# A change to a kernel

A Trainium2 kernel in raw Bass. Each change is traced through the code before it is run; then its result is given, and at the end why.

## The inputs

The reference program's inputs, by name, type and shape:

~~~text
x: float32 [8, 512, 256]
ctx_768: float32 [8, 512, 192]
L0_attn_W_Q: float32 [256, 16, 64]
L0_attn_W_K: float32 [256, 8, 64]
L0_attn_W_V: float32 [256, 8, 64]
L0_attn_W_out: float32 [64, 16, 256]
L0_attn_b_out: float32 [256]
L0_xattn_Wq: float32 [256, 512]
L0_xattn_Wk: float32 [192, 512]
L0_xattn_Wv: float32 [192, 512]
L0_xattn_Wout: float32 [512, 256]
L0_xattn_bout: float32 [256]
L0_ffn_sim_matrix: float32 [256, 16]
L0_ffn_gates: float32 [16]
L0_ffn_q_proj: float32 [16, 256, 64]
L0_ffn_k_proj: float32 [16, 256, 64]
L0_ffn_v_proj: float32 [16, 256, 64]
L0_ffn_o_proj: float32 [16, 64, 256]
L1_attn_Wg: float32 [256, 256]
L1_attn_bg: float32 [256]
L1_attn_Wv: float32 [256, 256]
L1_attn_bv: float32 [256]
L1_attn_Wo: float32 [256, 256]
L1_attn_bo: float32 [256]
L1_xattn_Wq: float32 [256, 256]
L1_xattn_bq: float32 [256]
L1_xattn_Wk: float32 [192, 256]
L1_xattn_bk: float32 [256]
L1_xattn_Wv: float32 [192, 256]
L1_xattn_bv: float32 [256]
L1_xattn_W1: float32 [256, 512]
L1_xattn_b1: float32 [512]
L1_xattn_W2: float32 [512, 256]
L1_xattn_b2: float32 [256]
L1_ffn_gate_w: float32 [8, 256]
L1_ffn_W1: float32 [8, 384, 256]
L1_ffn_W2: float32 [8, 256, 192]
L1_ffn_Ws1: float32 [768, 256]
L1_ffn_Ws2: float32 [256, 384]
~~~

## The kernel

This version passes the check below. Parts that the changes do not touch are left out, as marked.

~~~python
import math
from contextlib import ExitStack
import concourse.bass as bass
from concourse import mybir
F32 = mybir.dt.float32
BF16 = mybir.dt.bfloat16
U32 = mybir.dt.uint32
ALU = mybir.AluOpType
ACT = mybir.ActivationFunctionType
AX = mybir.AxisListType.X
P = 128
T = 512
D = 256
QT = T // P
KT = D // P
LN_EPS = 1e-5
S_BANKS, P_SLOTS = 3, 5
T_LAG, PV_LAG = 3, 4
def at(b, per, k):
    return b * per + max(k, 0)
# ... lines 21 to 60 left out
def pe_transpose_tokens(nc, pe, L, b, first):
# ... lines 62 to 64 left out
    for k in range(KT):
        pe.wait_ge(L.item_copied[k % 2], at(b, L.per[k % 2], 0))
        for t in range(QT):
            last = nc.tensor.transpose(L.J[k % 2][:, t * P:(t + 1) * P], L.tokens[:, t, k * P:(k + 1) * P], L.ident)
# ... lines 69 to 73 left out
        last = nc.tensor.matmul(out, w, x, start=(i == 0), stop=(i == len(parts) - 1))
# ... lines 75 to 83 left out
def affine_copy(nc, e, out, in_, scale, bias):
    if e == 0:
        return nc.scalar.activation(out, in_, ACT.Identity, bias=bias, scale=scale)
    return nc.vector.tensor_scalar(out, in_, scale, bias, ALU.mult, ALU.add)
def scale_copy(nc, e, out, in_, scale):
    if e == 0:
        return nc.scalar.activation(out, in_, ACT.Identity, scale=scale)
    return nc.vector.tensor_scalar(out, in_, scale, None, ALU.mult)
# ... lines 92 to 102 left out
def pool_bias(nc, pool, L, b, first):
    pool.wait_ge(L.residual_loaded, 16 * (b + 1))
    nc.gpsimd.tensor_tensor(L.residual, L.residual, L.bias, ALU.add).then_inc(L.residual_biased, 1)
def dve_add(nc, dve, L, b):
# ... lines 107 to 110 left out
    for t in range(QT):
        dve.wait_ge(L.y_ready, at(b, QT, t + 1))
        nc.vector.tensor_tensor(L.h[:, t, :], L.J[t % 2][:, 0:D], L.residual[:, t, :], ALU.add).then_inc(L.y_added, 1)
def dve_moments(nc, dve, L, b):
    for t in range(QT):
        dve.wait_ge(L.y_added, at(b, QT, t + 1))
        nc.vector.bn_stats(L.stats[:, t, :], L.h[:, t, :]).then_inc(L.stats_done, 1)
    for t in range(QT):
        dve.wait_ge(L.stats_done, at(b, QT, t + 1))
        apart(dve, L.passed["dve"])
        nc.vector.bn_aggr(L.moments[:, t, :], L.stats[:, t, :]).then_inc(L.aggr_done, 1)
    dve.wait_ge(L.aggr_done, at(b, QT, QT))
    nc.vector.tensor_scalar(L.var_eps, L.moments[:, :, 1], LN_EPS, None, ALU.add).then_inc(L.var_done, 1)
def dve_result(nc, dve, L, b):
    dve.wait_ge(L.rstd_done, b + 1)
    dve.wait_ge(L.stored, 16 * b)
    for t in range(QT):
        nc.vector.tensor_scalar(L.result[:, t, :], L.h[:, t, :], L.moments[:, t, 0:1], L.rstd[:, t:t + 1],
                                ALU.subtract, ALU.mult).then_inc(L.normed, 1)
# ... lines 130 to 137 left out
def pe_attention(nc, pe, A, b):
    U = QT * A.heads
    def scores(u):
        h, qt = divmod(u, QT)
        nk = unit_keys(A, u) * P
        S = A.S[u % S_BANKS]
        pe.wait_ge(A.exp_done, at(b, U, u - S_BANKS + 1))
        last = nc.tensor.matmul(S[:, 0:nk], A.query(h, qt), A.keys(h)[:, 0:nk], start=True, stop=not A.causal)
        if A.causal:
            last = nc.tensor.matmul(S[:, nk - P:nk], A.ident_bf, A.future, start=False, stop=True)
        last.then_inc(A.scores_ready, 1)
    def transposes(u):
        pe.wait_ge(A.probs_ready, at(b, U, u + 1))
        pe.wait_ge(A.probsT_copied, at(b, U, u - 1))
        for k in range(unit_keys(A, u)):
            last = nc.tensor.transpose(A.TB[u % 2][:, k * P:(k + 1) * P], A.probs[:, u % P_SLOTS, k * P:(k + 1) * P], A.ident)
        last.then_inc(A.probsT_ready, 1)
    def values(h):
        pe.wait_ge(A.probsT_copied, at(b, U, QT * h + QT))
        g, j = divmod(h, A.group)
        if j == 0:
            pe.wait_ge(A.z_copied, at(b, A.heads // A.group, g))
        for k in range(QT):
            c0 = k * P if A.causal else 0
            last = nc.tensor.matmul(A.Z[A.z_step * j:A.z_step * j + A.z_rows, c0:T], A.value(h, k), A.probsT[:, h % 2, k, c0:T],
# ... lines 163 to 171 left out
def act_attention(nc, act, A, b):
    U = QT * A.heads
    def copy_probsT(u):
        h, qt = divmod(u, QT)
# ... lines 176 to 178 left out
        nc.scalar.activation(A.probsT[:, h % 2, 0:n, qt * P:(qt + 1) * P],
                             A.TB[u % 2][:, 0:n * P].rearrange("p (k q) -> p k q", k=n), ACT.Copy).then_inc(A.probsT_copied, 1)
    def exps(u):
        nk = unit_keys(A, u) * P
        act.wait_ge(A.negmax_ready, at(b, U, u + 1))
        act.wait_ge(A.probsT_ready, at(b, U, u - P_SLOTS + 1))
        nc.scalar.activation(A.probs[:, u % P_SLOTS, 0:nk], A.S[u % S_BANKS][:, 0:nk], ACT.Exp,
# ... lines 186 to 191 left out
def dve_attention(nc, dve, A, b, norm_row=None):
    U = QT * A.heads
    def negmax(u):
        nk = unit_keys(A, u) * P
        dve.wait_ge(A.scores_ready, at(b, U, u + 1))
        nc.vector.tensor_reduce(A.negmax[:, u:u + 1], A.S[u % S_BANKS][:, 0:nk], AX, ALU.max, negate=True).then_inc(A.negmax_ready, 1)
# ... lines 198 to 200 left out
    def copy_z(g):
        dve.wait_ge(A.values_done, at(b, A.heads, (g + 1) * A.group))
        if A.z_bias is None:
            nc.vector.tensor_copy(A.zT[0:A.z_part, g, :], A.Z[0:A.z_part]).then_inc(A.z_copied, 1)
        else:
            nc.vector.tensor_scalar(A.zT[:, g, :], A.Z, A.z_bias[:, g:g + 1], None, ALU.add).then_inc(A.z_copied, 1)
# ... lines 207 to 218 left out
def pool_attention(nc, pool, A, b, norm_row=None):
    U = QT * A.heads
    for u in range(U):
        nk = unit_keys(A, u) * P
        pr = A.probs[:, u % P_SLOTS, 0:nk]
        pool.wait_ge(A.rinv_ready, at(b, U, u + 1))
        apart(pool, A.passed["pool"])
        nc.gpsimd.tensor_scalar(pr, pr, A.rinv[:, u:u + 1], 1.0, ALU.mult, ALU.mult).then_inc(A.probs_ready, 1)
# ... lines 227 to 230 left out
def build(nc, a, out, layers=(0, 1, 2, 3, 4, 5)):
    NB = a["x"].shape[0]
    ET = mybir.EngineType
    with ExitStack() as root:
        def sbt(name, shape, dt=F32):
            return root.enter_context(nc.sbuf_tensor(name, shape, dt))
        def psum(name):
            return root.enter_context(nc.psum_tensor(name, [P, T], F32))
# ... lines 239 to 246 left out
        xT = sbt("xT", [P, KT, T])
        small = sbt("small", [P, 64])
        banks = [psum(f"bank{i}") for i in range(8)]
        scratch = [nc.dram_tensor(f"tokens_after_{i}", [NB, T, D], F32).ap() for i in range(5)]
        ident = consts[:, 0:P]
# ... lines 252 to 261 left out
            def take(*shape):
                n = 1
                for s in shape:
                    n *= s
                v = buf[:, off[0]:off[0] + n]
                off[0] += n
                assert off[0] <= buf.shape[1], off[0]
                if len(shape) == 2:
                    v = v.rearrange("p (a b) -> p a b", a=shape[0])
                if len(shape) == 3:
                    v = v.rearrange("p (a b c) -> p a b c", a=shape[0], b=shape[1])
                return v
# ... lines 274 to 337 left out
        def common(l, per, bias):
# ... lines 339 to 347 left out
            L.tokens, L.residual, L.h, L.result, L.xT, L.J = tokens[:], residual[:], hbuf[:], result[:], xT[:], [banks[6][:], banks[7][:]]
            L.ident, L.ident_bf, L.future, L.minus_half, L.consts_loaded = ident, ident_bf, future, minus_half, consts_loaded
            L.stats = small[:, 0:24].rearrange("p (t s) -> p t s", t=QT)
# ... lines 351 to 361 left out
        def attention_of(L, take, heads, group, z_step, z_rows, causal, prefix=""):
# ... lines 363 to 365 left out
            L.probs_ready, L.probsT_ready, L.probsT_copied, L.values_done, L.z_copied, L.pads_zeroed = (
                L.sem(s) for s in ("probs_ready", "probsT_ready", "probsT_copied", "values_done", "z_copied", "pads_zeroed"))
            L.z_bias, L.z_part, L.heads, L.group, L.z_step, L.z_rows, L.causal = None, z_step * group, heads, group, z_step, z_rows, causal
            L.S, L.TB, L.Z = [banks[i][:] for i in range(S_BANKS)], [banks[3][:], banks[4][:]], banks[5][:]
            L.probs, L.probsT = take(P_SLOTS, T), take(2, QT, T)
            L.negmax, L.sums, L.rinv = take(U), take(U), take(U)
        def wide_attention(l, heads, kv_heads, causal, context):
            w = W[l]
            with nc.cleanup_on_exit():
# ... lines 375 to 380 left out
                L.qT, L.kz, L.v = take(qn, T), take(kv_heads, T), take(QT, 64 * kv_heads)
                L.zT = take(heads // 2, T)
                attention_of(L, take, heads, 2, 64, 64, causal)
                if context:
                    L.ctx_in = lambda b: a["ctxT"][bass.ds(b, 1)].rearrange("o (k p) t -> p (o k) t", p=96)
                    L.context = take(2, T)[0:96]
# ... lines 387 to 391 left out
                L.bias = bo.unsqueeze(1).broadcast_to([P, QT, D])
                def head_at(i):
                    c, j = divmod(i, 2)
                    kv = (c // 2) * 2 + j if not context else i
                    return c, kv
                L.query = lambda i, qt: L.qT[:, head_at(i)[0], qt * P:(qt + 1) * P]
# ... lines 398 to 474 left out
        def narrow_cross_attention(l):
            w = W[l]
            heads, d = 16, 16
            with nc.cleanup_on_exit():
                Q0, K0, V0 = 2, 4, 6
                n_items = 10
                L = common(l, [n_items // 2, n_items // 2], w["l1x_b2"].unsqueeze(1).broadcast_to([P, QT, D]))
                take = carve(arena)
                L.qT, L.kz, L.v = take(2, T), take(heads, T), take(QT, 32 * heads)
                L.zT, L.hT = take(4, T), take(4, T)
                attention_of(L, take, heads, 4, 32, 32, False)
                L.ctx_in = lambda b: a["ctxT"][bass.ds(b, 1)].rearrange("o (k p) t -> p (o k) t", p=96)
                L.context = take(2, T)[0:96]
# ... lines 488 to 491 left out
                L.query = lambda h, qt: L.qT[:, h // 8, qt * P:(qt + 1) * P]
# ... lines 493 to 495 left out
                with nc.Block() as block:
# ... lines 497 to 551 left out
                    def copy_hidden(eng, e, b):
                        for c in range(e, 4, 2):
# ... lines 554 to 556 left out
                            else:
                                last = nc.vector.tensor_scalar(L.hT[:, c, :], L.J[e], w["l1x_b1"][:, c:c + 1], 0.0, ALU.add, ALU.max)
# ... lines 559 to 589 left out
                    def _(pool):
# ... lines 591 to 593 left out
                        nc.gpsimd.tensor_scalar(bq_scaled, w["l1x_bq"], d ** -0.5, 1.0, ALU.mult, ALU.mult).then_inc(biases_made, 1)
                        for c in range(2):
                            nc.gpsimd.tensor_scalar(bk_masked[:, 8 * c:8 * c + 8], head_mask, w["l1x_bk"][:, c:c + 1], 1.0, ALU.mult, ALU.mult).then_inc(biases_made, 1)
# ... lines 597 to 600 left out
        def gated_experts(l):
            w = W[l]
            E, NC, NX = 8, 15, 12
            with nc.cleanup_on_exit():
# ... lines 605 to 607 left out
                L.acts, silu, scaled = take(NC, T), take(2, T), take(2, T)
                wT, logits, shifted, exps, scores, gates = take(T), take(QT, E), take(QT, E), take(QT, E), take(QT, E), take(QT, E)
                top, picked, picked2, index_f, index = take(QT, 8), take(QT, E), take(QT, E), take(QT, 8), take(QT, 8).bitcast(U32)
                peak, total, inverse = take(QT), take(QT), take(QT)
                Y, G, WB = ([banks[3 * i + j][:] for i in range(2)] for j in range(3))
# ... lines 613 to 617 left out
                with nc.Block() as block:
# ... lines 619 to 622 left out
                    def _(pe):
# ... lines 624 to 632 left out
                        def chunks(b):
                            for i, c in enumerate(order):
                                if i == NC - NX:
# ... lines 636 to 638 left out
                                    for t in range(QT):
                                        last = nc.tensor.transpose(L.J[1][0:E, t * P:(t + 1) * P], gates[:, t, :], L.ident)
# ... lines 641 to 665 left out
                    def _(act):
                        def head(b):
                            copy_transposed(nc, act, L, b, 0)
                            wait_item(act, L, b, 2)
                            nc.scalar.activation(logits, L.J[0][:, 0:QT * E].rearrange("p (t e) -> p t e", t=QT), ACT.Copy).then_inc(L.item_copied[0], 1)
# ... lines 671 to 683 left out
                    def _(dve):
                        dve.wait_ge(consts_loaded, 32)
                        def head(b):
                            copy_transposed(nc, dve, L, b, 1)
                            steps = [0]
                            def step(ins):
                                steps[0] += 1
                                ins.then_inc(route_step, 1)
# ... lines 692 to 694 left out
                            step(nc.vector.tensor_reduce(peak, logits, AX, ALU.max))
                            nc.vector.tensor_tensor(shifted, logits, peak.unsqueeze(2).broadcast_to([P, QT, E]), ALU.subtract).then_inc(shifted_ready, 1)
                            dve.wait_ge(exps_ready, b + 1)
                            step(nc.vector.tensor_reduce(total, exps, AX, ALU.add))
                            step(nc.vector.reciprocal(inverse, total))
                            step(nc.vector.tensor_tensor(scores, exps, inverse.unsqueeze(2).broadcast_to([P, QT, E]), ALU.mult))
# ... lines 701 to 705 left out
                            ids = iota[:, 0:E].unsqueeze(1).broadcast_to([P, QT, E])
                            nc.vector.tensor_tensor(picked2, ids, index_f[:, :, 1:2].broadcast_to([P, QT, E]), ALU.is_equal)
                            step(nc.vector.tensor_tensor(picked, ids, index_f[:, :, 0:1].broadcast_to([P, QT, E]), ALU.is_equal))
                            step(nc.vector.tensor_tensor(picked, picked, picked2, ALU.add))
                            dve.wait_ge(L.item_ready[1], at(b, 2, 0))
                            nc.vector.tensor_tensor(gates, scores, picked, ALU.mult).then_inc(gates_ready, 1)
                            assert steps[0] == STEPS
                        def chunks(b):
                            for i, c in enumerate(order):
# ... lines 715 to 720 left out
                                if c >= NX:
                                    nc.vector.tensor_tensor(L.acts[:, c, :], Y[s], silu[:, s, :], ALU.mult).then_inc(chunk_done, 1)
                                    continue
                                nc.vector.tensor_tensor(scaled[:, s, :], Y[s], silu[:, s, :], ALU.mult).then_inc(scaled_done, 1)
                                dve.wait_ge(scaled_done, at(b, NX, i - (NC - NX) + 1))
                                nc.vector.tensor_tensor(L.acts[:, c, :], WB[s], scaled[:, s, :], ALU.mult).then_inc(chunk_done, 1)
# ... lines 727 to 740 left out
        def mixture_attention(l):
            w = W[l]
            E, d = 16, 64
            with nc.cleanup_on_exit():
# ... lines 745 to 747 left out
                L.qT, L.kT, qkv = take(T), take(T), take(3 * QT, d)
                product = [take(E, d), take(E, d)]
                mixed, L.mixT, L.zT = take(QT, E * d), take(8, T), take(1, T)
                attention_of(L, take, 1, 1, d, d, True)
                ones, sim_square, sim_unit, sim_norm, sim_inverse, sigmoid = take(P), take(KT, E), take(KT, E), take(E), take(E), take(E)
# ... lines 753 to 757 left out
                L.query = lambda h, qt: L.qT[:, qt * P:(qt + 1) * P]
# ... lines 759 to 770 left out
                with nc.Block() as block:
# ... lines 772 to 775 left out
                    def _(pe):
# ... lines 777 to 779 left out
                        for k in range(KT):
                            last = nc.tensor.matmul(L.Z[:, 0:E], ones, sim_square[:, k, :], start=(k == 0), stop=(k == KT - 1))
                        last.then_inc(norm2_ready, 1)
                        pe.wait_ge(sim_ready, 1)
                        def project(b, first):
# ... lines 785 to 790 left out
                            for m in range(NM):
# ... lines 792 to 795 left out
                                for k in range(KT):
                                    last = nc.tensor.matmul(banks[m % RING][:], L.xT[:, k, t * P:(t + 1) * P],
                                                            w["l0f_wqkv"][:, kind * KT + k, 512 * half:512 * half + 512], start=(k == 0), stop=(k == KT - 1))
                                last.then_inc(moe_ready, 1)
                        def attend(b):
                            pe.wait_ge(reduced, at(b, 12, 12))
                            pe.wait_ge(L.y_added, QT * b)
                            for kind, item in ((1, 3), (0, 4)):
# ... lines 804 to 806 left out
                                for t in range(QT):
                                    last = nc.tensor.transpose(L.J[e][0:d, t * P:(t + 1) * P], qkv[:, kind * QT + t, :], L.ident)
# ... lines 809 to 814 left out
                            for t in range(QT):
                                last = nc.tensor.transpose(L.Z[:, d * t:d * t + d], L.zT[0:d, 0, t * P:(t + 1) * P], L.ident[0:d, 0:d])
                            last.then_inc(zt_ready, 1)
                        def output(b, more):
# ... lines 819 to 821 left out
                            for c in range(8):
                                pe.wait_ge(mix_copied[c % 2], at(b, 4, c // 2))
                                for t in range(QT):
                                    last = nc.tensor.transpose(L.J[c % 2][:, t * P:(t + 1) * P], mixed[:, t, c * P:(c + 1) * P], L.ident)
# ... lines 826 to 841 left out
                    def _(act):
                        wait_weights(act, l)
                        nc.scalar.activation(sigmoid, w["l0f_gates"], ACT.Exp, scale=-1.0).then_inc(exp_gates_done, 1)
                        def project(b):
# ... lines 846 to 852 left out
                            nc.scalar.activation(raw, L.J[0][:, 0:QT * E].rearrange("p (t e) -> p t e", t=QT), ACT.Copy).then_inc(L.item_copied[0], 1)
# ... lines 854 to 867 left out
                    def _(dve):
# ... lines 869 to 871 left out
                        def setup_do(ins):
                            setup[0] += 1
                            ins.then_inc(setup_step, 1)
                            dve.wait_ge(setup_step, setup[0])
                        dve.wait_ge(exp_gates_done, 1)
                        setup_do(nc.vector.tensor_scalar(sigmoid, sigmoid, 1.0, None, ALU.add))
                        setup_do(nc.vector.reciprocal(sigmoid, sigmoid))
                        dve.wait_ge(norm2_ready, 1)
                        nc.vector.tensor_copy(sim_norm, L.Z[:, 0:E]).then_inc(norm2_ready, 1)
# ... lines 881 to 883 left out
                        nc.vector.tensor_tensor(sim_unit, w["l0f_sim"], sim_inverse.unsqueeze(1).broadcast_to([P, KT, E]), ALU.mult).then_inc(sim_ready, 1)
                        def project(b):
                            copy_transposed(nc, dve, L, b, 1)
                            steps = [0]
                            def step(ins):
                                steps[0] += 1
                                ins.then_inc(route_step, 1)
# ... lines 891 to 896 left out
                            for t in range(QT):
                                step(nc.vector.scalar_tensor_tensor(logits[:, t, :], raw[:, t, :], inv_length[:, t:t + 1], sigmoid, ALU.mult, ALU.subtract))
# ... lines 899 to 905 left out
                            nc.vector.tensor_tensor(shifted, gated, peak.unsqueeze(2).broadcast_to([P, QT, E]), ALU.subtract).then_inc(shifted_ready, 1)
                            step(nc.vector.tensor_scalar(idle, top[:, :, 0], 0.0, None, ALU.is_le))
                            step(nc.vector.tensor_copy(index_f, index))
                            ids = iota[:, 0:E].unsqueeze(1).broadcast_to([P, QT, E])
                            step(nc.vector.tensor_tensor(fallback, ids, index_f[:, :, 0:1].broadcast_to([P, QT, E]), ALU.is_equal))
                            step(nc.vector.tensor_tensor(fallback2, ids, index_f[:, :, 1:2].broadcast_to([P, QT, E]), ALU.is_equal))
                            step(nc.vector.tensor_tensor(fallback, fallback, fallback2, ALU.add))
                            step(nc.vector.tensor_tensor(fallback, fallback, idle.unsqueeze(2).broadcast_to([P, QT, E]), ALU.mult))
                            step(nc.vector.tensor_tensor(active, active, fallback, ALU.add))
                            dve.wait_ge(exps_ready, b + 1)
                            step(nc.vector.tensor_tensor(masked, exps, active, ALU.mult))
                            step(nc.vector.tensor_reduce(total, masked, AX, ALU.add))
                            step(nc.vector.reciprocal(inverse, total))
                            step(nc.vector.tensor_tensor(weights_, masked, inverse.unsqueeze(2).broadcast_to([P, QT, E]), ALU.mult))
                            assert steps[0] == STEPS, steps[0]
                            for m in range(NM):
                                t, kind, half = m // 6, m // 2 % 3, m % 2
                                dve.wait_ge(moe_ready, at(b, NM, m + 1))
                                part = product[m // 2 % 2][:, 8 * half:8 * half + 8, :]
                                nc.vector.tensor_tensor(part, banks[m % RING][:].rearrange("p (e d) -> p e d", e=8),
                                                        weights_[:, t, 8 * half:8 * half + 8].unsqueeze(2).broadcast_to([P, 8, d]), ALU.mult).then_inc(moe_copied, 1)
                                if half == 1:
                                    dve.wait_ge(moe_copied, at(b, NM, m + 1))
                                    nc.vector.tensor_reduce(qkv[:, kind * QT + t, :], product[m // 2 % 2].rearrange("p e d -> p d e"), AX, ALU.add).then_inc(reduced, 1)
                        def attend(b):
# ... lines 931 to 934 left out
                            for t in range(QT):
                                nc.vector.tensor_tensor(mixed[:, t, :].rearrange("p (e d) -> p e d", e=E),
                                                        L.Z[:, d * t:d * t + d].unsqueeze(1).broadcast_to([P, E, d]),
                                                        weights_[:, t, :].unsqueeze(2).broadcast_to([P, E, d]), ALU.mult).then_inc(mixed_done, 1)
# ... lines 939 to 950 left out
                    def _(pool):
                        nc.gpsimd.memset(ones, 1.0).then_inc(L.pads_zeroed, 1)
                        nc.gpsimd.memset(L.qT, 0.0).then_inc(L.pads_zeroed, 1)
                        nc.gpsimd.memset(L.kT, 0.0).then_inc(L.pads_zeroed, 1)
                        nc.gpsimd.memset(halves, 0.5).then_inc(L.pads_zeroed, 1)
                        wait_weights(pool, l)
                        nc.gpsimd.tensor_tensor(sim_square, w["l0f_sim"], w["l0f_sim"], ALU.mult).then_inc(squared, 1)
                        pool.wait_ge(L.pads_zeroed, 4)
                        pool.wait_ge(norm2_ready, 2)
                        nc.gpsimd.tensor_tensor(sim_norm, sim_norm, halves, ALU.pow).then_inc(norm_done, 1)
                        def lengths(b):
                            pool.wait_ge(lengths_done, QT * (b + 1))
                            nc.gpsimd.tensor_tensor(length, length2, halves[:, 0:QT], ALU.pow).then_inc(length_ready, 1)
                        lengths(0)
                        with nc.Fori(0, NB - 1, engines=[ET.Pool]) as b:
                            pool_attention(nc, pool, L, b)
                            lengths(b + 1)
                            pool_rstd(nc, pool, L, b)
                        pool_attention(nc, pool, L, NB - 1)
# ... lines 970 to 977 stand in the diff
                sem = L.sem
                take = carve(arena)
                L.eT, L.ez, L.v, L.zT = take(2, T), take(H, T), take(QT, 32 * H), take(4, T)
                probs, probsT, tanhs, LT = take(P_SLOTS, 2 * P), take(2, QT * 2 * P), take(NT, 2 * P), take(T)
# ... lines 982 to 990 stand in the diff
                    sem(n) for n in ("lb_ready", "dot_ready", "tanh_done", "tanh_masked", "corr_done", "corr_masked", "inv_ready", "stat_ready", "fit_ready", "stat_step"))
                exp_done, rinv_ready, probs_ready, probsT_ready, probsT_copied, values_done, z_copied = (
                    sem(n) for n in ("exp_done", "rinv_ready", "probs_ready", "probsT_ready", "probsT_copied", "values_done", "z_copied"))
                def first_col(u):
                    return P if u % QT == 0 else 0
                with nc.Block() as block:
                    @block.sync
                    def _(sp):
                        sp_stream(nc, sp, L, NB)
                    @block.tensor
                    def _(pe):
                        wait_weights(pe, l)
                        pe.wait_ge(zeroed, 3)
                        def project(b, first):
                            pe_transpose_tokens(nc, pe, L, b, first)
                            wait_items_copied(pe, L, b, 1)
                            for t in range(QT):
                                for j, wt in enumerate((w["l1a_wv"], w["l1a_wg"])):
                                    pe_item(nc, pe, L, b, 2 + 2 * t + j, L.J[j][:, 0:D], [(L.xT[:, k, t * P:(t + 1) * P], wt[:, k, :]) for k in range(KT)])
                        def turn(b):
                            pe.wait_ge(unit_ready, b + 1)
                            pe.wait_ge(L.y_added, QT * b)
                            for c in range(2):
                                pe.wait_ge(L.item_copied[c], at(b, L.per[c], 5))
                                for t in range(QT):
                                    last = nc.tensor.transpose(L.J[c][:, t * P:(t + 1) * P], unit[:, t, c * P:(c + 1) * P], L.ident)
                                last.then_inc(L.item_ready[c], 1)
                            pe.wait_ge(L.item_copied[0], at(b, 7, 6))
                            pe.wait_ge(half_ready, b + 1)
                            apart(pe, L.passed["pe"])
                            for t in range(QT):
                                last = nc.tensor.transpose(L.J[0][0:H, t * P:(t + 1) * P], half_ln[:, H * t:H * t + H], L.ident)
                            last.then_inc(L.item_ready[0], 1)
                        def attend(b):
                            wait_items_copied(pe, L, b, 12)
                            def log_norms(h):
                                pe.wait_ge(tanh_done, at(b, U, QT * (h - 1)))
                                nc.tensor.matmul(LB[h % 2], w["l1a_head_rows"][:, h, :], LT, start=True, stop=True).then_inc(lb_ready, 1)
                            def dots(u):
                                h, qt = divmod(u, QT)
                                c0 = first_col(u)
                                pe.wait_ge(corr_done, at(b, U, u - 1))
                                nc.tensor.matmul(S[u % 2][:, c0:2 * P], L.eT[:, h // 8, qt * P:(qt + 1) * P],
# ... lines 1034 to 1045 stand in the diff
                                for k in range(QT):
                                    n = min(2 * P, T - k * P)
                                    last = nc.tensor.matmul(Z[32 * j:32 * j + 32, k * P:k * P + n], L.v[:, k, 32 * h:32 * h + 32],
                                                            probsT[:, h % 2, 2 * P * k:2 * P * k + n], start=(k == 0), stop=(k == QT - 1), skip_group_check=True)
                                last.then_inc(values_done, 1)
                            log_norms(0)
                            for s in range(U + EXP_LAG + 6):
                                if s % QT == 0 and s // QT + 1 < H:
                                    log_norms(s // QT + 1)
# ... lines 1055 to 1064 stand in the diff
                                v = s - EXP_LAG - 4
                                if v >= 0 and v % QT == QT - 1 and v < U:
                                    values(v // QT)
                        def output(b, more):
                            pe.wait_ge(z_copied, at(b, 4, 4))
                            pe.wait_ge(L.item_copied[0], 7 * (b + 1) + 5 * more)
                            pe.wait_ge(L.item_copied[1], 6 * (b + 1) + 5 * more)
                            pe_output(nc, pe, L, b, L.zT, [w["l1a_wo"][:, c, :] for c in range(4)])
                        project(0, True)
                        turn(0)
                        with nc.Fori(0, NB - 1, engines=[ET.PE]) as b:
                            attend(b)
                            project(b + 1, False)
                            output(b, 1)
                            turn(b + 1)
                        attend(NB - 1)
                        output(NB - 1, 0)
                    def copy_units(eng, e, b):
                        wait_item(eng, L, b, 10 + e)
                        scale_copy(nc, e, L.eT[:, e, :], L.J[e], 1.0)
# ... lines 1085 to 1088 left out
                    def _(act):
# ... lines 1090 to 1094 left out
                                wait_item(act, L, b, 2 + 2 * t)
                                scale_copy(nc, 0, L.v[:, t, :].rearrange("p (h c) -> p h c", c=32)[:, :, 0:d],
                                           L.J[0][:, 0:D].rearrange("p (h c) -> p h c", c=d), 1.0).then_inc(L.item_copied[0], 1)
                            act.wait_ge(floor_ready, b + 1)
                            nc.scalar.activation(ln_norm2, norm2, ACT.Ln).then_inc(ln_ready, 1)
                            act.wait_ge(ln_ready, b + 1)
                            nc.scalar.activation(inv_norm, ln_norm2, ACT.Exp, scale=-0.5).then_inc(guess_ready, 1)
                        def turn(b):
                            copy_units(act, 0, b)
                            wait_item(act, L, b, 12)
                            nc.scalar.activation(LT[0:H], L.J[0][0:H], ACT.Copy).then_inc(L.item_copied[0], 1)
                        def attend(b):
                            for s in range(U + EXP_LAG + 5):
                                if s < U:
                                    h, qt = divmod(s, QT)
                                    c0 = first_col(s)
                                    act.wait_ge(lb_ready, at(b, H, h + 1))
                                    act.wait_ge(corr_done, at(b, U, s - NT + 1))
                                    nc.scalar.activation(tanhs[:, s % NT, c0:2 * P], LB[h % 2][:, (qt - 1) * P + c0:(qt + 1) * P], ACT.Tanh,
                                                         bias=half_ln[:, H * qt + h:H * qt + h + 1]).then_inc(tanh_done, 1)
# ... lines 1115 to 1133 stand in the diff
                            attend(b)
                            project(b + 1)
                            turn(b + 1)
                        attend(NB - 1)
                    @block.vector
                    def _(dve):
                        wait_weights(dve, l)
                        dve.wait_ge(consts_loaded, 32)
                        def project(b):
                            copy_transposed(nc, dve, L, b, 1)
                            for t in range(QT):
                                wait_item(dve, L, b, 3 + 2 * t)
                                nc.vector.tensor_tensor(g[:, t, :], L.J[1][:, 0:D], w["l1a_bg"], ALU.add).then_inc(L.item_copied[1], 1)
                            dve.wait_ge(squared, b + 1)
                            nc.vector.tensor_reduce(norm2, unit.rearrange("p t (h c) -> p (t h) c", c=d), AX, ALU.add).then_inc(norm2_ready, 1)
                            dve.wait_ge(norm2_ready, b + 1)
                            nc.vector.tensor_scalar(norm2, norm2, 1e-36, None, ALU.max).then_inc(floor_ready, 1)
                        def units(b):
                            dve.wait_ge(guess_ready, b + 1)
                            nc.vector.tensor_tensor(newton, inv_norm, norm2, ALU.mult).then_inc(chain, 1)
                            dve.wait_ge(chain, at(b, 4, 1))
                            nc.vector.tensor_tensor(newton, newton, inv_norm, ALU.mult).then_inc(chain, 1)
                            dve.wait_ge(chain, at(b, 4, 2))
                            nc.vector.tensor_scalar(newton, newton, -0.5, 1.5, ALU.mult, ALU.add).then_inc(chain, 1)
                            dve.wait_ge(chain, at(b, 4, 3))
                            nc.vector.tensor_tensor(inv_norm, inv_norm, newton, ALU.mult).then_inc(chain, 1)
                            dve.wait_ge(chain, at(b, 4, 4))
                            nc.vector.tensor_tensor(unit.rearrange("p t (h c) -> p (t h) c", c=d), g.rearrange("p t (h c) -> p (t h) c", c=d),
                                                    inv_norm.unsqueeze(2).broadcast_to([P, U, d]), ALU.mult).then_inc(unit_ready, 1)
# ... lines 1163 to 1182 stand in the diff
                                if norm_row is not None and s == 18:
                                    dve_result(nc, dve, L, norm_row)
                                u = s - DOT_LAG
# ... lines 1186 to 1200 stand in the diff
                                    dve.wait_ge(exp_done, at(b, U, v + 1))
                                    nc.vector.reciprocal(rinv[:, v:v + 1], sums[:, v:v + 1]).then_inc(rinv_ready, 1)
                                    dve.wait_ge(rinv_ready, at(b, U, v + 1))
                                    pr = probs[:, v % P_SLOTS, c0:2 * P]
                                    nc.vector.tensor_scalar(pr, pr, rinv[:, v:v + 1], None, ALU.mult).then_inc(probs_ready, 1)
                                v = s - EXP_LAG - 6
                                if 0 <= v < U and v % 16 == 15:
                                    n = v // 16
                                    dve.wait_ge(values_done, at(b, H, 4 * n + 4))
                                    nc.vector.tensor_scalar(L.zT[:, n, :], Z, w["l1a_bv"][:, n:n + 1], None, ALU.add).then_inc(z_copied, 1)
                        project(0)
                        units(0)
                        copy_units(dve, 1, 0)
                        attend(0)
                        with nc.Fori(0, NB - 1, engines=[ET.DVE]) as b:
                            project(b + 1)
                            dve_add(nc, dve, L, b)
                            units(b + 1)
                            copy_units(dve, 1, b + 1)
                            attend(b + 1, norm_row=b)
                        dve_add(nc, dve, L, NB - 1)
                        dve_norm(nc, dve, L, NB - 1)
                    @block.gpsimd
                    def _(pool):
                        nc.gpsimd.memset(L.v, 0.0).then_inc(zeroed, 1)
                        nc.gpsimd.memset(LT, 0.0).then_inc(zeroed, 1)
                        nc.gpsimd.memset(ones, 1.0).then_inc(zeroed, 1)
                        pool.wait_ge(zeroed, 3)
                        wait_weights(pool, l)
# ... lines 1230 to 1256 stand in the diff
                        attend(0)
                        with nc.Fori(0, NB - 1, engines=[ET.Pool]) as b:
                            norms(b + 1)
                            attend(b + 1, norm_row=b)
                        pool_rstd(nc, pool, L, NB - 1)
        with nc.Block() as block:
            @block.sync
            def _(sp):
                nc.sync.dma_start(consts[:, 0:a["consts"].shape[1]], a["consts"]).then_inc(consts_loaded, 16)
                nc.sync.dma_start(arena[:, 0:P], a["future"]).then_inc(consts_loaded, 16)
                load_weights(sp, layers[0])
            @block.vector
            def _(dve):
                dve.wait_ge(consts_loaded, 32)
                nc.vector.tensor_copy(ident_bf, ident)
                nc.vector.tensor_copy(future, arena[:, 0:P])
        for l in layers:
            if l == 0:
                wide_attention(0, 16, 8, True, False)
# ... lines 1276 to 1285 left out
def lay_out(inputs):
# ... lines 1287 to 1291 left out
    def rows(v):
        return np.ascontiguousarray(np.broadcast_to(v[None, :], (128, v.shape[0])))
# ... lines 1294 to 1311 left out
    a["l1x_bq"] = np.ascontiguousarray(i["L1_xattn_bq"].reshape(2, 128).T)
    a["l1x_bk"] = np.ascontiguousarray(i["L1_xattn_bk"].reshape(2, 128).T)
    padcol = lambda v: np.ascontiguousarray(np.concatenate([v.reshape(16, 16), np.zeros((16, 16), v.dtype)], 1).reshape(4, 128).T)
    a["l1x_bv"] = padcol(i["L1_xattn_bv"])
    a["l1x_b1"] = np.ascontiguousarray(i["L1_xattn_b1"].reshape(4, 128).T)
# ... lines 1317 to 1322 left out
    a["l1a_wg"] = tiles(np.ascontiguousarray(i["L1_attn_Wg"].T))
    a["l1a_wv"] = tiles(np.ascontiguousarray(i["L1_attn_Wv"].T))
    a["l1a_wo"] = tiles(pad(np.ascontiguousarray(i["L1_attn_Wo"].T)))
# ... lines 1326 to 1333 left out
    down = np.concatenate([i["L1_ffn_W2"].transpose(0, 2, 1).reshape(-1, 256), i["L1_ffn_Ws2"].T], 0)
    a["l1f_wy"] = tiles(np.ascontiguousarray(np.concatenate([W1[:, :192].reshape(-1, 256), Ws1[:384]], 0).T))
    a["l1f_wg"] = tiles(np.ascontiguousarray(np.concatenate([W1[:, 192:].reshape(-1, 256), Ws1[384:]], 0).T))
    a["l1f_w2"] = tiles(np.ascontiguousarray(down))
    a["l1f_gate"] = tiles(np.ascontiguousarray(i["L1_ffn_gate_w"].T))
# ... lines 1339 to 1369 left out
~~~

## The check

Each version is built for the chip and then run in the instruction-level simulator with its race detector on. The run must end, and the outputs must be finite and agree with the reference within bounds. A version can fail by a data race, a semaphore race, a deadlock, NaN or inf, wrong values, a read of memory that it has not written, or a refusal by the build. The simulator fills memory that was never written with NaN and refuses most reads of bytes that still belong to an earlier tile.

## Change 1, to the kernel above

~~~diff
--- before.py
+++ after.py
@@ -970,8 +970,9 @@
                         pool_rstd(nc, pool, L, NB - 1)
         def windowed_attention(l):
             w = W[l]
-            H, d, NA, NT = 16, 16, 28, 8
-            DOT_LAG, CORR_LAG, EXP_LAG = 3, 4, 23
+            H, d, NA, NT = 16, 16, 18, 8
+            FIT = 8
+            DOT_LAG, CORR_LAG, EXP_LAG = 4, 5, 16
             U = QT * H
             with nc.cleanup_on_exit():
                 L = common(l, [7, 6], w["l1a_bo"].unsqueeze(1).broadcast_to([P, QT, D]))
@@ -982,9 +983,9 @@
                 g, unit, ones = take(QT, D), take(QT, D), take(P)
                 norm2, ln_norm2, inv_norm, newton, half_ln = (take(U) for _ in range(5))
                 rowsum, inv_denom, fit, sums, rinv = (take(U) for _ in range(5))
-                denom_sum, denom_inv = take(QT), take(QT)
+                denom_sum, denom_inv = take(FIT // QT), take(FIT // QT)
                 corr = take_rest_of_odd(NA, 2 * P)
-                S, LB, TB, Z, stat = [banks[0][:], banks[1][:]], [banks[2][:], banks[6][:]], [banks[3][:], banks[4][:]], banks[5][:], banks[7][:, 0:16]
+                S, LB, TB, Z, stat = [banks[0][:], banks[1][:]], [banks[2][:], banks[6][:]], [banks[3][:], banks[4][:]], banks[5][:], banks[7][:, 0:FIT]
                 zeroed, squared, norm2_ready, floor_ready, ln_ready, guess_ready, half_ready, unit_ready, chain = (
                     sem(n) for n in ("zeroed", "squared", "norm2_ready", "floor_ready", "ln_ready", "guess_ready", "half_ready", "unit_ready", "chain"))
                 lb_ready, dot_ready, tanh_done, tanh_masked, corr_done, corr_masked, inv_ready, stat_ready, fit_ready, stat_step = (
@@ -1034,12 +1035,13 @@
                                                  L.ez[:, h, (qt - 1) * P + c0:(qt + 1) * P], start=True, stop=True).then_inc(dot_ready, 1)
                             def transposes(u):
                                 pe.wait_ge(probs_ready, at(b, U, u + 1))
-                                pe.wait_ge(probsT_copied, at(b, U, u - 1))
+                                pe.wait_ge(probsT_copied, at(b, U // 2, u // 2 - 1))
                                 for c in range(first_col(u), 2 * P, P):
-                                    last = nc.tensor.transpose(TB[u % 2][:, c:c + P], probs[:, u % P_SLOTS, c:c + P], L.ident)
+                                    x = u % 2 * 2 * P + c
+                                    last = nc.tensor.transpose(TB[u // 2 % 2][:, x:x + P], probs[:, u % P_SLOTS, c:c + P], L.ident)
                                 last.then_inc(probsT_ready, 1)
                             def values(h):
-                                pe.wait_ge(probsT_copied, at(b, U, QT * h + QT))
+                                pe.wait_ge(probsT_copied, at(b, U // 2, 2 * h + 2))
                                 j = h % 4
                                 if j == 0:
                                     pe.wait_ge(z_copied, at(b, 4, h // 4))
@@ -1055,10 +1057,10 @@
                                 if 0 <= s - DOT_LAG < U:
                                     dots(s - DOT_LAG)
                                 v = s - DOT_LAG - 2
-                                if v % 16 == 0 and 16 <= v <= U:
-                                    n = v // 16 - 1
-                                    pe.wait_ge(inv_ready, at(b, 4, n + 1))
-                                    nc.tensor.matmul(stat, ones, inv_denom[:, 16 * n:16 * n + 16], start=True, stop=True).then_inc(stat_ready, 1)
+                                if v % FIT == 0 and FIT <= v <= U:
+                                    n = v // FIT - 1
+                                    pe.wait_ge(inv_ready, at(b, U // FIT, n + 1))
+                                    nc.tensor.matmul(stat, ones, inv_denom[:, FIT * n:FIT * n + FIT], start=True, stop=True).then_inc(stat_ready, 1)
                                 v = s - EXP_LAG - 2
                                 if 0 <= v < U:
                                     transposes(v)
@@ -1115,19 +1117,19 @@
                                 v = s - EXP_LAG
                                 if 0 <= v < U:
                                     c0 = first_col(v)
-                                    act.wait_ge(fit_ready, at(b, 4, v // 16 + 1))
-                                    act.wait_ge(corr_masked, at(b, U, v + 1))
+                                    act.wait_ge(fit_ready, at(b, U // FIT, v // FIT + 1))
+                                    act.wait_ge(corr_masked, at(b, U // 2, v // 2 + 1))
                                     act.wait_ge(probsT_ready, at(b, U, v - P_SLOTS + 1))
                                     nc.scalar.activation(probs[:, v % P_SLOTS, c0:2 * P], corr[:, v % NA, c0:2 * P], ACT.Exp,
                                                          scale=fit[:, v:v + 1], accum_out=sums[:, v:v + 1]).then_inc(exp_done, 1)
                                 v = s - EXP_LAG - 3
-                                if 0 <= v < U:
-                                    h, qt = divmod(v, QT)
-                                    c0 = first_col(v)
+                                if 0 <= v < U and v % 2 == 1:
+                                    h, qt = divmod(v - 1, QT)
+                                    c0 = first_col(v - 1)
                                     x0 = 2 * P * qt - P + c0
                                     act.wait_ge(probsT_ready, at(b, U, v + 1))
                                     act.wait_ge(values_done, at(b, H, h - 1))
-                                    nc.scalar.activation(probsT[:, h % 2, x0:x0 + 2 * P - c0], TB[v % 2][:, c0:2 * P], ACT.Copy).then_inc(probsT_copied, 1)
+                                    nc.scalar.activation(probsT[:, h % 2, x0:x0 + T - c0], TB[v // 2 % 2][:, c0:T], ACT.Copy).then_inc(probsT_copied, 1)
                         project(0)
                         turn(0)
                         with nc.Fori(0, NB - 1, engines=[ET.Activation]) as b:
@@ -1163,20 +1165,20 @@
                             nc.vector.tensor_scalar(half_ln, ln_norm2, 0.25, 0.25 * math.log(1e8), ALU.mult, ALU.add).then_inc(half_ready, 1)
                         def attend(b, norm_row=None):
                             def stats(n):
-                                part = inv_denom[:, 16 * n:16 * n + 16]
-                                dve.wait_ge(corr_done, at(b, U, 16 * n + 16))
-                                nc.vector.tensor_scalar(part, rowsum[:, 16 * n:16 * n + 16], 1.0 / (4 * T), 1.0, ALU.mult, ALU.add).then_inc(stat_step, 1)
-                                dve.wait_ge(stat_step, at(b, 12, 3 * n + 1))
+                                part = inv_denom[:, FIT * n:FIT * n + FIT]
+                                dve.wait_ge(corr_done, at(b, U, FIT * n + FIT))
+                                nc.vector.tensor_scalar(part, rowsum[:, FIT * n:FIT * n + FIT], 1.0 / (4 * T), 1.0, ALU.mult, ALU.add).then_inc(stat_step, 1)
+                                dve.wait_ge(stat_step, at(b, 3 * U // FIT, 3 * n + 1))
                                 nc.vector.reciprocal(part, part).then_inc(inv_ready, 1)
                             def fitness(n):
-                                dve.wait_ge(stat_ready, at(b, 4, n + 1))
-                                nc.vector.tensor_reduce(denom_sum, stat.rearrange("p (h q) -> p h q", h=4), AX, ALU.add).then_inc(stat_step, 1)
-                                dve.wait_ge(stat_step, at(b, 12, 3 * n + 2))
+                                dve.wait_ge(stat_ready, at(b, U // FIT, n + 1))
+                                nc.vector.tensor_reduce(denom_sum, stat.rearrange("p (h q) -> p h q", q=QT), AX, ALU.add).then_inc(stat_step, 1)
+                                dve.wait_ge(stat_step, at(b, 3 * U // FIT, 3 * n + 2))
                                 nc.vector.reciprocal(denom_inv, denom_sum).then_inc(stat_step, 1)
-                                dve.wait_ge(stat_step, at(b, 12, 3 * n + 3))
-                                nc.vector.scalar_tensor_tensor(fit[:, 16 * n:16 * n + 16].rearrange("p (h q) -> p h q", h=4),
-                                                               inv_denom[:, 16 * n:16 * n + 16].rearrange("p (h q) -> p h q", h=4), 0.25,
-                                                               denom_inv.unsqueeze(2).broadcast_to([P, 4, QT]), ALU.mult, ALU.mult).then_inc(fit_ready, 1)
+                                dve.wait_ge(stat_step, at(b, 3 * U // FIT, 3 * n + 3))
+                                nc.vector.scalar_tensor_tensor(fit[:, FIT * n:FIT * n + FIT].rearrange("p (h q) -> p h q", q=QT),
+                                                               inv_denom[:, FIT * n:FIT * n + FIT].rearrange("p (h q) -> p h q", q=QT), 0.25,
+                                                               denom_inv.unsqueeze(2).broadcast_to([P, FIT // QT, QT]), ALU.mult, ALU.mult).then_inc(fit_ready, 1)
                             for s in range(U + EXP_LAG + 7):
                                 if norm_row is not None and s == 8:
                                     dve_moments(nc, dve, L, norm_row)
@@ -1186,15 +1188,15 @@
                                 if 0 <= u < U:
                                     c0 = first_col(u)
                                     dve.wait_ge(dot_ready, at(b, U, u + 1))
-                                    dve.wait_ge(tanh_masked, at(b, U, u + 1))
+                                    dve.wait_ge(tanh_masked, at(b, U // 2, u // 2 + 1))
                                     dve.wait_ge(exp_done, at(b, U, u - NA + 1))
                                     nc.vector.scalar_tensor_tensor(corr[:, u % NA, c0:2 * P], tanhs[:, u % NT, c0:2 * P], 1.0, S[u % 2][:, c0:2 * P],
                                                                    ALU.add, ALU.mult, accum_out=rowsum[:, u:u + 1]).then_inc(corr_done, 1)
-                                    if u % 16 == 15:
-                                        stats(u // 16)
+                                    if u % FIT == FIT - 1:
+                                        stats(u // FIT)
                                 v = s - DOT_LAG - 2
-                                if v % 16 == 0 and 16 <= v <= U:
-                                    fitness(v // 16 - 1)
+                                if v % FIT == 0 and FIT <= v <= U:
+                                    fitness(v // FIT - 1)
                                 v = s - EXP_LAG - 1
                                 if 0 <= v < U:
                                     c0 = first_col(v)
@@ -1230,27 +1232,29 @@
                         def norms(b):
                             pool.wait_ge(L.item_copied[1], at(b, 6, 5))
                             nc.gpsimd.tensor_tensor(unit, g, g, ALU.mult).then_inc(squared, 1)
-                        def mask(tile, u, fill):
-                            ins = nc.gpsimd.affine_select(out=tile[:, P:2 * P], in_=tile[:, P:2 * P], compare_op=ALU.is_ge, fill=fill,
-                                                          base=0, pattern=[[-1, P]], channel_multiplier=1)
-                            if u % QT:
-                                ins = nc.gpsimd.affine_select(out=tile[:, 0:P], in_=tile[:, 0:P], compare_op=ALU.is_ge, fill=fill,
-                                                              base=0, pattern=[[1, P]], channel_multiplier=-1)
-                            return ins
+                        def mask(ring, slots, u, fill):
+                            i = u % slots
+                            own = ring[:, i:i + 2, P:2 * P]
+                            ins = nc.gpsimd.affine_select(out=own, in_=own, compare_op=ALU.is_ge, fill=fill,
+                                                          base=0, pattern=[[0, 2], [-1, P]], channel_multiplier=1)
+                            n = 1 if u % QT == 0 else 2
+                            before = ring[:, i + 2 - n:i + 2, 0:P]
+                            return nc.gpsimd.affine_select(out=before, in_=before, compare_op=ALU.is_ge, fill=fill,
+                                                           base=0, pattern=[[0, n], [1, P]], channel_multiplier=-1)
                         def attend(b, norm_row=None):
-                            for s in range(U + CORR_LAG):
+                            for s in range(1, U + CORR_LAG + 1, 2):
                                 if s < U:
                                     pool.wait_ge(tanh_done, at(b, U, s + 1))
                                     apart(pool, L.passed["pool"])
-                                    mask(tanhs[:, s % NT, :], s, no_tanh).then_inc(tanh_masked, 1)
+                                    mask(tanhs, NT, s - 1, no_tanh).then_inc(tanh_masked, 1)
                                 u = s - CORR_LAG
                                 if u >= 0:
-                                    pool.wait_ge(corr_done, at(b, U, u + 1))
+                                    pool.wait_ge(corr_done, at(b, U, u + 2))
                                     apart(pool, L.passed["pool"])
-                                    mask(corr[:, u % NA, :], u, no_prob).then_inc(corr_masked, 1)
+                                    mask(corr, NA, u, no_prob).then_inc(corr_masked, 1)
                                 if norm_row is not None and s == 15:
                                     pool_rstd(nc, pool, L, norm_row)
-                                if s == U // 2:
+                                if s == U // 2 + 1:
                                     pool_bias(nc, pool, L, b, False)
                         no_tanh, no_prob = nc.gpsimd.to_reg(-1.0), nc.gpsimd.to_reg(-1e30)
                         norms(0)
~~~

### Trace

1. Hunks in order.
- Constants: ring `NA` 28→18, new `FIT = 8`, lags `DOT_LAG, CORR_LAG, EXP_LAG = 4, 5, 16`. `U` stays 64, `NT` 8.
- Scratch: `denom_sum`, `denom_inv` go from 4 to 2 columns; `stat` is bank 7, columns 0:8.
- PE transposes: two units share one TB bank (3 or 4); `probsT_copied` now counts pairs.
- PE statistics matmul: groups of 8 on `inv_ready`, `stat_ready`.
- ACT: `fit_ready` per 8 units, `corr_masked` per pair, one `probsT` copy per pair.
- DVE `stats`/`fitness`: 8 groups, `stat_step` 24 per row.
- DVE corr: `tanh_masked` per pair.
- Pool: `mask` takes a ring and a pair of slots; the loop is `range(1, U + CORR_LAG + 1, 2)`.

2. Space and rings. `corr` shrinks from 28 to 18 slots of 256 columns and the two denominators shrink. `take_rest_of_odd` is left out; its demand only falls. Both 18 and 8 are even, so a pair starting at an even slot never wraps: `ring[:, i:i + 2, ...]` reaches 17 at most for `corr` and 7 for `tanhs`.

3. TB pairing. Units 0 and 1 write bank `TB[0]` at x = 128..255 (unit 0, `first_col` 128) and 256..511 (unit 1). Units 2 and 3 fill all 512 columns of `TB[1]`. The ACT copy for v=1 has h=0, qt=0, c0=128, x0=0 and length 384, from `TB[0][:, 128:512]`. For v=3, qt=2, c0=0, x0=384, length 512, ending at 896. `values` with k=3 reads 768..895, so every byte it reads is written. Could PE overwrite TB before the copy? Unit 4 waits `probsT_copied` ≥ 1, which is pair 0's copy; unit 63 waits 30, which is pair 29, the previous holder of its bank. That closes. Head h waits 2h+2, which is both its pairs.

4. Statistics. `stats(0)` runs at DVE s=11 (u=7), `fitness(0)` at s=14, `stats(1)` at s=19. `stat_step` runs 1, 2, 3, then 4, and the waits 3n+1, 3n+2, 3n+3 match; the row total is 24 = `3 * U // FIT`. PE's matmul for n=0 is at s=14, after `dots(10)`. `fitness(7)` falls at v=64, s=70, inside DVE's range of 87 and PE's of 86. Could `stat` be overwritten while it is read? The matmul for n+1 waits `inv_ready` n+2, raised by `stats(n+1)`, which DVE issues after waiting on the step of `fitness(n)`'s reduce. Ordered. The reduce views 8 columns as h=2, q=4 and gives 2 values, the new size of `denom_sum`.

5. Lags in the middle of the stream. ACT step s does exp of v=s-16 and needs `fit_ready` v//8+1. For v=8 this is `fitness(1)` at DVE s=22, against ACT step 24. DVE step 22 also scales v=5, whose exp is ACT step 21: earlier, so no cycle. `corr` for u waits `exp_done` u-17, which is the exp of u-18, ACT step u-2, against DVE step u+4. Tanh s waits `corr_done` s-7, the corr of s-8. That needs the tanh pair ending at s-7 at the latest, which is already issued. The exp of v waits `probsT_ready` v-4, the transposes of v-5, PE step v+13. These all close.

6. Pool mask contents. The own-window call covers columns 128:256 of both slots with pattern `[[0, 2], [-1, P]]`, the same predicate per slot. For u%4==0, n=1 gives `ring[:, i + 1:i + 2, 0:P]`, so the unwritten left half of the first slot is skipped; for u%4==2 both are masked. Since u is always even, those are the only cases. The hooks at s=15 and at `U // 2 + 1` = 33 fall on odd trips and are met.

7. Pool loop by hand, first trips. s=1: waits `tanh_done` 2, masks tanh pair 0,1. u=-4, skipped. s=3: tanh 2,3; u=-2, skipped. s=5: tanh 4,5; u=0, waits `corr_done` u+2 = 2, masks corr pair 0,1. DVE's corr of 0 and 1 waits `tanh_masked` 1, raised at s=1. Good. Middle, s=33: tanh 32,33; u=28, waits 30.

8. Pool loop, last trips. `range(1, U + CORR_LAG + 1, 2)` is `range(1, 70, 2)`, which gives 1, 3, ..., 67, 69. s=63: tanh pair 62,63, u=58. s=65: u=60. s=67: u=62, waits `corr_done` 64, and masks the last real pair 62,63. `corr_masked` is now 32, complete for the row. s=69: u=64. Is there an upper guard? The line is `if u >= 0:` with no bound by `U`. The trip therefore executes `pool.wait_ge(L…)`'s counterpart `pool.wait_ge(corr_done, at(b, U, u + 2))` with value 64b + 66. The first half of that trip is skipped because 69 < 64 is false.

9. Correction of the quoting in step 8: the line is only `pool.wait_ge(corr_done, at(b, U, u + 2))`. Can 66 be reached for b=0? `corr_done` is raised once per unit by the DVE `scalar_tensor_tensor` under `0 <= u < U`, so row 0 supplies exactly 64. The other two must come from units 0 and 1 of row 1. Those wait `tanh_masked` at `at(1, 32, 1)` = 33, raised by Pool's `attend(1)`. Pool issues that only after `attend(0)` ends. Earlier still, DVE's `project(1)` waits `squared` ≥ 2, raised by Pool's `norms(1)`, which is also behind `attend(0)`. Pool waits for DVE and DVE for Pool: a cycle. If there is only one row, nothing ever raises the count past 64. Later rows would show the same cycle, and the last row can never supply 64·NB + 2.

10. Could anything else raise `corr_done`? It is a semaphore named for this layer, and the printed increments are that one line only. The earlier loop, `range(U + CORR_LAG)` with u up to 63, had no such trip. With the new odd lag 5, the stop value of 70 admits s=69.

11. Does another failure precede it? Row 0 runs through its stream in order by steps 3 to 6. Ring reuse is ordered: tanh s follows the corr of s-8, and corr slot reuse follows the exp, which follows `corr_masked`. `apart` and `head_mask`-like helpers are left out; nothing printed there changes. The zero-step pattern in `affine_select` is the only new operand form; the Trainium skill does not say whether it is limited.

12. Weighing. The pairing, banks and group counts close. The surplus Pool trip at s=69 is certain on every schedule and blocks Pool at the end of row 0 of the windowed layer. The forecast is that the run stops with Pool waiting on `corr_done` 66 and DVE on Pool's `squared`: a deadlock.

Verdict before the run: it deadlocks (chance of passing: 4 in 100).

### Result

The version deadlocked.

~~~text
DeadlockException: Deadlock detected!
simulate(): machine quiescent with 42 timeline(s) still parked — deadlock:
  core 0 I-10137: parked on SemWait { wait: SyncWait { sync_type: semaphore, id: 130, ant_name: Some("l3_floor_ready"), wait_mode: sem_ge_reg, wait_value: None, wait_reg: Some("Activation_tmp_10134") }, receive_overhead_ns: 8 }
  core 0 I-11373: parked on SemWait { wait: SyncWait { sync_type: semaphore, id: 128, ant_name: Some("l3_squared"), wait_mode: sem_ge_reg, wait_value: None, wait_reg: Some("DVE_tmp_11370") }, receive_overhead_ns: 7 }
  core 0 I-12643: parked on SemWait { wait: SyncWait { sync_type: semaphore, id: 140, ant_name: Some("l3_corr_done"), wait_mode: sem_ge_imm, wait_value: Some(66), wait_reg: None }, receive_overhead_ns: 8 }
  core 0 I-7838: parked on SemWait { wait: SyncWait { sync_type: semaphore, id: 117, ant_name: Some("l3_y_added"), wait_mode: sem_ge_reg, wait_value: None, wait_reg: Some("SP_tmp_7835") }, receive_overhead_ns: 0 }
  core 0 I-8730: parked on SemWait { wait: SyncWait { sync_type: semaphore, id: 117, ant_name: Some("l3_y_added"), wait_mode: sem_ge_reg, wait_value: None, wait_reg: Some("PE_tmp_8240") }, receive_overhead_ns: 29 }
[cut]
~~~

## Trying a fix

Steps 8 and 9 found it. I-12643, parked on `l3_corr_done` for 66, is Pool in the s=69 trip of row 0; I-11373, parked on `l3_squared`, is DVE in `project(1)`. The repair must end the pair loop at s=67.

~~~diff
--- before.py
+++ after.py
@@ -1243,5 +1243,5 @@
                                                            base=0, pattern=[[0, n], [1, P]], channel_multiplier=-1)
                         def attend(b, norm_row=None):
-                            for s in range(1, U + CORR_LAG + 1, 2):
+                            for s in range(1, U + CORR_LAG, 2):
                                 if s < U:
                                     pool.wait_ge(tanh_done, at(b, U, s + 1))
~~~

`range(1, 69, 2)` ends at 67, where u is 62 and the wait is for 64, exactly what a row supplies. All 32 tanh pairs and 32 corr pairs are still masked, and the hooks at 15 and 33 stay. Row 0's attention stream reached its end on PE, ACT and DVE, so the build accepted the paired patterns. The risk left is a race or wrong values in later rows; their waits restart at full row totals, so passing is likely. Chance of passing: 90 in 100.

The patched version passed the check.

The pass confirms that the surplus trip was the fault and that the masks, banks and groups hold in the simulator; the patched version was not run on a chip. The patch cures the fault, adds no order and gives up nothing of the change. "The repair must end the pair loop at s=67" is too strong: a bound `0 <= u < U` on the second half of the trip would also do.

## Why change 1 failed

The rule comes from the code: a wait must not ask for more increments than can be issued before the waiter proceeds. Before the change, `range(U + CORR_LAG)` with a step of one ended at u = 63, so the bare `if u >= 0:` needed no upper bound. A chip would hang too: these are real semaphore waits, and the Trainium skill's page on debugging hangs lists unsatisfiable waits as a cause.

The trace in hindsight. The forecast was right, and for the real cause. Steps 8 and 9 decided it and hold on a recount.

Step 8's garbled "`pool.wait_ge(L…)`'s counterpart" is put right in step 9. Step 11 is false in "the only new operand form": the two-slot operands `ring[:, i:i + 2, P:2 * P]` and `ring[:, i + 2 - n:i + 2, 0:P]` are new as well.

The patched version keeps those masks, the paired TB banks and the groups of 8, so the build and the simulator accept them; no chip run is shown. Step 2's space claim rests on the left-out `take_rest_of_odd`. The trace named no second fault, and the run showed none.

To carry over. When the step or a lag of a lagged loop changes, list its last trip for each stage, and compare every wait value there with the increments that can be issued before the waiting engine moves on.
